# A change to a kernel

A Trainium2 kernel in raw Bass. Each change is traced through the code before it is run; then its result is given, and at the end why.

## The inputs

The reference program's inputs, by name, type and shape:

~~~text
L0_attn_x: float32 [2, 512, 256]
L0_attn_w_qkv: float32 [256, 768]
L0_attn_w_out: float32 [256, 256]
L0_attn_q_gamma: float32 [16]
L0_attn_k_gamma: float32 [16]
L0_ffn_w_gate: float32 [256, 1024]
L0_ffn_w_up: float32 [256, 1024]
L0_ffn_w_down: float32 [1024, 256]
L0_c: float32 [2, 256]
L0_wmod: float32 [256, 1536]
L1_attn_in_proj_w: float32 [512, 256]
L1_attn_gate_proj_w: float32 [512, 256]
L1_attn_out_proj_w: float32 [256, 512]
L1_attn_conv_weight: float32 [512, 4]
L1_attn_conv_bias: float32 [512]
L1_attn_dt_w: float32 [8, 64]
L1_attn_dt_b: float32 [8]
L1_attn_A_log: float32 [8, 64]
L1_attn_B: float32 [8, 64]
L1_attn_C: float32 [8, 64]
L1_attn_D: float32 [8, 64]
L1_ffn_W1: float32 [1024, 256]
L1_ffn_W2: float32 [256, 1024]
L1_ffn_W3: float32 [1024, 256]
L1_c: float32 [2, 256]
L1_wmod: float32 [256, 1536]
~~~

## The kernel

This version passes the check below. Parts that the changes do not touch are left out, as marked.

~~~python
from contextlib import ExitStack
import numpy as np
import concourse.bass as bass
from concourse import mybir
F32 = mybir.dt.float32
R32 = mybir.dt.float32r
I32 = mybir.dt.int32
BF16 = mybir.dt.bfloat16
ALU = mybir.AluOpType
ACT = mybir.ActivationFunctionType
AX = mybir.AxisListType
P = 128
NB, SEQ, D = 2, 512, 256
TT = SEQ // P
DC = D // P
NH, HD = 16, 16
HALF = HD // 2
# ... lines 18 to 20 left out
INNER = 512
KC = INNER // P
SH, SHD = 8, 64
TAPS = 4
SLOT = 64
SHIFT = 3 * HD
HPG = 4
NG = NB * NH // HPG
GPB = NH // HPG
RING = 7
LN_EPS, RMS_EPS = 1e-5, 1e-6
# ... lines 32 to 34 left out
C_ID = 0
C_HAD = C_ID + P
C_MASK = C_HAD + P
C_COS = C_MASK + SEQ
C_SIN = C_COS + TT * HD
# ... lines 40 to 84 stand in the diff
    s += [("ln", 2, 0), ("proj", 0), ("y", 1, 1), ("had",), ("dt", 0), ("ln", 2, 1), ("proj", 1), ("spread", 0), ("dt", 1)]
    s += [("y", 2, 0), ("spread", 1), ("ln", 3, 0)]
    s += gu(3, 0, 0, 4) + [("y", 2, 1)] + gu(3, 0, 4, 7) + [("ln", 3, 1)] + gu(3, 0, 7, 8)
    s += gu(3, 1, 0, 5) + [("y", 3, 0)] + gu(3, 1, 5, 8) + [("y", 3, 1)]
    return s
def products(stage):
# ... lines 91 to 98 stand in the diff
        return [(n, stage[1], j) for j in range(2) for n in ("qT", "kT")]
    if k in ("modT", "mx", "st", "maxT", "oN", "dt"):
        return [stage]
    if k == "pv":
        return []
    if k == "aT":
        return [("aT", stage[1], c) for c in range(DC)]
# ... lines 106 to 116 left out
def adaln_blocks(nc, x, wqkv, wout, gammas, wgu0, wdn0, wmod, cT, wproj, woutp, chan, dtw, dtb, wgu1, w2t, consts, spread_sel, out):
# ... lines 118 to 122 left out
    with ExitStack() as ctx:
        cursor = [(nc.sbuf_base + 31) // 32 * 32]
        def at(name, shape, dt=F32):
            n = int(np.prod(shape[1:])) * (2 if dt == BF16 else 4)
            t = nc.alloc_sbuf_tensor_at(name, shape, dt, offset=cursor[0])
            cursor[0] += (n + 31) // 32 * 32
            return t
        cst = at("cst", [P, C_END])
        sel = at("sel", [P, KC, P], R32)
# ... lines 132 to 135 left out
        neg_a = at("neg_a", [P, KC])
        dtw_s = at("dtw_s", [P, KC, SH])
        dtb_s = at("dtb_s", [SH, 1])
        c_s = at("c_s", [P, 2, DC, NB])
        silu_c = at("silu_c", [P, 2, DC, NB])
        modT = at("modT", [P, 2, 4, DC, NB])
        gates = at("gates", [P, 2, 2, NB, D])
        stats = at("stats", [P, TT, 6])
# ... lines 144 to 152 stand in the diff
        wout_s = at("wout_s", [P, DC, D])
# ... lines 154 to 161 stand in the diff
        hf = at("hf", [P, DC, SEQ])
        yt = at("yt", [P, 2, D])
        area = cursor[0]
        qkp = at("qkp", [P, TT, 2, NH, SLOT], R32)
# ... lines 166 to 174 stand in the diff
        PTc = at("PTc", [P, HPG, SEQ // 2])
        oT = at("oT", [P, SEQ])
        junk = at("junk", [P, 3, SEQ], BF16)
# ... lines 178 to 194 stand in the diff
        pj_hi = at("pj_hi", [P, KC, 2, DC, P], R32)
        pj_lo = at("pj_lo", [P, KC, 2, DC, P], R32)
        wdn_s = at("wdn_s", [P, FC, D])
        woutp_s = at("woutp_s", [P, KC, D])
        w2a = at("w2a", [P, FC, D])
        hidden_at = cursor[0]
        H = at("H", [P, NB, FC, SEQ])
# ... lines 202 to 213 left out
        cursor[0] = hidden_at + NB * FC * SEQ * 4
# ... lines 215 to 227 left out
        ident = cst[:, C_ID:C_ID + P]
# ... lines 229 to 235 left out
        def sem(name):
            return ctx.enter_context(nc.semaphore(name))
        bank_full = [sem(f"bank_full{i}") for i in range(RING)]
        bank_free = [sem(f"bank_free{i}") for i in range(RING)]
        x_in = [sem(f"x_in{b}") for b in range(NB)]
        wq_in, cst_in, wout_in = sem("wq_in"), sem("cst_in"), sem("wout_in")
        wmod_in = [sem("wmod_in0"), sem("wmod_in1")]
        c_in, gam_in, chan_in, sel_in = sem("c_in"), sem("gam_in"), sem("chan_in"), sem("sel_in")
        stage_in = [sem("stage_in0"), sem("stage_in1")]
        wdn_in, woutp_in, w2_in = sem("wdn_in"), sem("woutp_in"), sem("w2_in")
# ... lines 246 to 258 stand in the diff
        conv_begun, xc_done = sem("conv_begun"), sem("xc_done")
        sp_e_done, sp_l_done, dts_done = sem("sp_e_done"), sem("sp_l_done"), sem("dts_done")
        decay_done, skip_done, y_done, comb_done = (
            sem("decay_done"), sem("skip_done"), sem("y_done"), sem("comb_done"))
        w2_mixed = sem("w2_mixed")
        sel_done, rope_done = sem("sel_done"), sem("rope_done")
        def ps(u):
            return bank[place[u][0]]
# ... lines 267 to 269 left out
        def filled(eng, u):
            eng.wait_ge(bank_full[place[u][0]], place[u][1] + 1)
        def read(eng, u):
            eng.wait_ge(bank_free[place[u][0]], place[u][1] + 1)
# ... lines 274 to 277 left out
        def free(ins, u):
            ins.then_inc(bank_free[place[u][0]], 1)
        block = ctx.enter_context(nc.Block())
        NCONST = 5
        @block.sync
        def _(sp):
            xv = x.rearrange("(b t p) d -> b p t d", b=NB, p=P)
            ov = out.rearrange("(b t p) d -> b p t d", b=NB, p=P)
            sp.dma_start(X[:, 0:TT, :], xv[0]).then_inc(x_in[0], 16)
            sp.dma_start(c_s[:], cT).then_inc(c_in, 16)
            sp.dma_start(cst[:], consts).then_inc(cst_in, 16)
            sp.dma_start(wmod_s[:, 0], wmod[:, 0]).then_inc(wmod_in[0], 16)
            sp.dma_start(wq_raw[:], wqkv).then_inc(wq_in, 16)
            sp.dma_start(gam[:], gammas).then_inc(gam_in, 16)
            sp.dma_start(wmod_s[:, 1], wmod[:, 1]).then_inc(wmod_in[1], 16)
            sp.dma_start(X[:, TT:2 * TT, :], xv[1]).then_inc(x_in[1], 16)
# ... lines 294 to 313 stand in the diff
            sp.dma_start(wdn_s[:], wdn0).then_inc(wdn_in, 16)
            sp.wait_ge(x_done, 4)
            sp.dma_start(woutp_s[:], woutp).then_inc(woutp_in, 16)
            sp.dma_start(w2a[:], w2t).then_inc(w2_in, 16)
            for i in range(6, 10):
                stage_load(i)
            for b in range(NB):
                for i in range(TT // 2):
                    sp.wait_ge(x_done, 2 * (2 * 3 + b) + i + 1)
                    sp.dma_start(ov[b][:, 2 * i:2 * i + 2, :], X[:, TT * b + 2 * i:TT * b + 2 * i + 2, :]).then_inc(out_done, 16)
            sp.wait_ge(out_done, 16 * TT)
        @block.gpsimd
        def _(pool):
            g = nc.gpsimd
            chain = [0]
            def link(ins):
                chain[0] += 1
# ... lines 331 to 346 stand in the diff
                    j = i % 4 if i < 4 else i - 6
                    hi_t, lo_t = (gua_hi, gua_lo) if j < 2 else (gub_hi, gub_lo)
                    j = j % 2
                else:
                    hi_t, lo_t, j = pj_hi, pj_lo, i - 4
                pool.wait_ge(stage_in[i % 2], 16 * (i // 2 + 1))
                link(g.tensor_copy(hi_t[:, 2 * j:2 * j + 2], half))
                g.tensor_tensor(lo_t[:, 2 * j:2 * j + 2], half, hi_t[:, 2 * j:2 * j + 2].bitcast(F32), ALU.subtract).then_inc(stage_split, 1)
# ... lines 355 to 364 left out
            def comb(b, k):
                n = KC * b + k
                pool.wait_ge(y_done, n + 1)
                read(pool, ("gt", b, k))
                g.tensor_tensor(gt[b][:, k], yv[:, k % 2], gt[b][:, k], ALU.mult).then_inc(comb_done, 1)
            g.memset(vp[:, :, :, :, HD:32], 0.0).then_inc(pool_consts, 1)
            g.memset(qkp[:, :, :, :, SHIFT:SLOT].bitcast(F32), 0.0).then_inc(pool_consts, 1)
            g.memset(KT[:].bitcast(F32), 0.0).then_inc(pool_consts, 1)
            pool.wait_ge(pool_consts, 3)
            g.memset(vp[:, :, :, :, HD:HD + 1], 1.0).then_inc(pool_consts, 1)
# ... lines 375 to 392 stand in the diff
                    split_stage(3)
            split_stage(4)
            split_stage(5)
# ... lines 396 to 419 left out
        def _(act):
            a = nc.scalar
            chain = [0]
            def link(ins):
                chain[0] += 1
                ins.then_inc(act_chain, 1)
                act.wait_ge(act_chain, chain[0])
            def ln(n, b):
                i, l, k = 2 * n + b, n // 2, 2 * (n % 2)
                read(act, ("modT", l))
                if i:
                    act.wait_ge(h_done, i)
                if n:
                    h_used(act, n - 1, b)
                for c in range(DC):
                    u = ("ln", n, b, c)
                    filled(act, u)
                    sh, sc = modT[:, l, k, c, b:b + 1], modT[:, l, k + 1, c, b:b + 1]
                    a.activation(hf[:, c], ps(u)[:], ACT.Identity, bias=sh, scale=sc)
                    free(a.activation(h_hi[:, b, c], ps(u)[:], ACT.Identity, bias=sh, scale=sc), u)
            def qkv_in(n):
# ... lines 441 to 475 stand in the diff
                for i in range((4, 4, 2)[s]):
                    u = ("st", gr, s, i)
                    filled(act, u)
# ... lines 479 to 482 left out
                    free(a.activation(dst, src, ACT.Exp), u)
            def aT_out(b):
                if b:
                    filled(act, ("y", 0, b - 1, 1))
                for c in range(DC):
                    u = ("aT", b, c)
                    filled(act, u)
                    free(a.copy(aT[:, c], ps(u)[:]), u)
# ... lines 491 to 537 left out
            def spread(b):
# ... lines 539 to 541 left out
                for k in range(KC):
                    n = KC * b + k
                    u = ("spread", b, k)
                    filled(act, u)
# ... lines 546 to 548 left out
                    a.activation(skip[:, k % 2], xc[b][:, k], ACT.Copy, scale=ch[:, k, S_D:S_D + 1]).then_inc(skip_done, 1)
            act.wait_ge(c_in, 16)
            a.activation(silu_c[:], c_s[:], ACT.Silu).then_inc(silu_c_done, 1)
# ... lines 552 to 581 stand in the diff
                    if b == 0 and f == 2:
                        aT_out(1)
                    if f % 4 == 1 and (b or f > 1):
                        n = GB * b + f // 4 - 1
                        absolute(n // GB, n % GB)
                    if b == 0 and f == 6:
                        ln(1, 1)
# ... lines 589 to 608 left out
        def _(dve):
            v = nc.vector
            chain = [0]
            def link(ins):
                chain[0] += 1
                ins.then_inc(dve_chain, 1)
                dve.wait_ge(dve_chain, chain[0])
            def rsqrt(y, x, t):
                link(v.tensor_scalar(y.bitcast(I32), x.bitcast(I32), -0.5, RSQRT_GUESS, ALU.mult, ALU.add))
                for _ in range(3):
                    link(v.tensor_tensor(t, y, y, ALU.mult))
                    link(v.scalar_tensor_tensor(t, t, -0.5, x, ALU.mult, ALU.mult))
                    link(v.scalar_tensor_tensor(y, t, 1.5, y, ALU.add, ALU.mult))
            def ln_stats(n, b):
                i = 2 * n + b
                if n == 0:
                    dve.wait_ge(x_in[b], 16)
                if i:
                    dve.wait_ge(xn_done, i)
                for t in range(TT):
                    last = v.bn_stats(stats[:, t], X[:, TT * b + t])
                link(last)
                for t in range(TT):
                    last = v.bn_aggr(mv[:, t], stats[:, t])
                link(last)
                link(v.tensor_scalar(ln_ve[:], mv[:, :, 1], LN_EPS, None, ALU.add))
                rsqrt(ln_rs[:], ln_ve[:], nt[:, 0:TT])
                if i:
                    filled(dve, ("ln", (i - 1) // 2, (i - 1) % 2, DC - 1))
                for t in range(TT):
                    last = v.tensor_scalar(xn[:, t], X[:, TT * b + t], mv[:, t, 0:1], ln_rs[:, t:t + 1], ALU.subtract, ALU.mult)
                last.then_inc(xn_done, 1)
            def ln_lo(n, b):
                i = 2 * n + b
                read(dve, ("ln", n, b, DC - 1))
                v.tensor_tensor(h_lo[:, b], hf[:], h_hi[:, b].bitcast(F32), ALU.subtract).then_inc(h_done, 1)
# ... lines 645 to 666 stand in the diff
                for w in range(2):
                    s = HD ** -0.5 if w == 0 else 1.0
                    gm = gam[:, w].unsqueeze(1)
                    v.scalar_tensor_tensor(rope_c[:, :, w], cosv, s, gm.broadcast_to([P, TT, HD]), ALU.mult, ALU.mult)
                    for o, g0, sign in ((0, HALF, -1.0), (HALF, 0, 1.0)):
# ... lines 672 to 704 stand in the diff
                        m = TT * h + t + TT * HPG * gr
                        if m >= 3:
                            read(dve, ("mx", (m - 3) // (TT * HPG), (m - 3) // TT % HPG, (m - 3) % TT))
                        free(v.tensor_tensor_reduce(out=junk[:, m % 3, 0:n], in0=ps(u)[:, 0:n], in1=mask[:, SEQ - n:SEQ], scale=1.0,
                                                    scalar=LOWEST, op0=ALU.add, op1=ALU.max,
                                                    accum_out=mx[:, gr % 2, t, h:h + 1]), u)
            def negate(gr):
                u = ("maxT", gr)
                filled(dve, u)
                if gr:
                    dve.wait_ge(shift_in[(gr - 1) % 2], 16 * HPG * ((gr - 1) // 2 + 1))
                free(v.tensor_scalar(negm[:], ps(u)[0:HPG], -1.0, None, ALU.mult), u)
            def pv_out(gr):
                dve.wait_ge(pv_done, 3 * gr + 3)
                if gr:
                    filled(dve, ("oN", gr - 1))
                v.tensor_copy(oT[:], pv_bank[:]).then_inc(pv_free, 1)
            def normalise(gr):
# ... lines 723 to 728 stand in the diff
                    read(dve, ("oN", gr - 1))
                m = ps(u)[:].rearrange("p (t h e) -> p t h e", t=TT, h=HPG)
                link(v.reciprocal(rc[:], m[:, :, :, HD]))
                dst = att[:, :, gb * HPG * HD:(gb + 1) * HPG * HD].rearrange("p t (h d) -> p t h d", d=HD)
                free(v.tensor_tensor(dst, m[:, :, :, 0:HD], rc[:].unsqueeze(3).broadcast_to([P, TT, HPG, HD]), ALU.mult), u)
            def residual(n, b):
                l, k = n // 2, n % 2
                for i in range(TT // 2):
                    u = ("y", n, b, i)
                    filled(dve, u)
                    if 2 * (2 * n + b) + i:
                        dve.wait_ge(x_done, 2 * (2 * n + b) + i)
                    gt_b = gates[:, l, k, b].unsqueeze(1).broadcast_to([P, 2, D])
                    free(v.tensor_tensor(yt[:], ps(u)[:].rearrange("p (t d) -> p t d", t=2), gt_b, ALU.mult), u)
                    read(dve, u)
                    xs = X[:, TT * b + 2 * i:TT * b + 2 * i + 2]
                    v.tensor_tensor(xs, xs, yt[:], ALU.add).then_inc(x_done, 1)
                dve.wait_ge(x_done, 2 * (2 * n + b) + 2)
# ... lines 747 to 791 left out
            def softplus(b):
# ... lines 793 to 802 left out
                v.tensor_tensor(dts[32:32 + SH], sp_c[:], dts[0:SH].bitcast(F32), ALU.subtract).then_inc(dts_done, 1)
            def mix(b):
                for k in range(KC):
# ... lines 806 to 809 left out
                    free(v.scalar_tensor_tensor(drive[:], ps(u)[:], ch[:, k, S_B:S_B + 1], xc[b][:, k], ALU.mult, ALU.mult), u)
                    read(dve, u)
                    if n:
                        dve.wait_ge(y_done, n)
                    link(v.tensor_tensor_scan(state[:], decay[:, k % 2], drive[:], 0.0, ALU.mult, ALU.add))
                    dve.wait_ge(skip_done, n + 1)
                    if n >= 2:
# ... lines 817 to 878 stand in the diff
                for f in range(FC):
                    hidden(1, b, f)
                    if todo:
                        sparsify(*todo.pop(0))
# ... lines 883 to 922 left out
        def _(pe):
            mm, tr = nc.tensor.matmul, nc.tensor.transpose
# ... lines 925 to 928 left out
            def ln(n, b):
                pe.wait_ge(xn_done, 2 * n + b + 1)
                if n == 0 and b == 0:
                    pe.wait_ge(cst_in, 16)
                for c in range(DC):
                    u = ("ln", n, b, c)
                    claim(pe, u)
                    for t in range(TT):
                        last = tr(ps(u)[:, P * t:P * t + P], xn[:, t, P * c:P * c + P], ident)
                    fill(last, u)
            def mod_T(l):
                pe.wait_ge(wmod_in[l], 16)
# ... lines 941 to 962 stand in the diff
                    pe.wait_ge(h_done, b + 1)
                    pe.wait_ge(wq_split, 1)
                for u, o, n in ((("qk", b, t), 0, 2 * D), (("v", b, t), 2 * D, D)):
# ... lines 966 to 971 left out
            def heads(gr):
                b, g4 = gr // GPB, gr % GPB
                pe.wait_ge(qk_split, TT * (b + 1))
                if gr == 0:
                    pe.wait_ge(pool_consts, NCONST)
                for j in range(2):
                    for w, nm in enumerate(("qT", "kT")):
                        u = (nm, gr, j)
                        claim(pe, u)
                        for t in range(TT):
                            h0 = HPG * g4 + 2 * j
                            last = tr(ps(u)[:, P * t:P * t + P], qkp[:, t, w, h0:h0 + 2, :].rearrange("p h e -> p (h e)").bitcast(F32), ident)
                        fill(last, u)
            def score_max(gr, h, t):
# ... lines 986 to 995 stand in the diff
                u = ("maxT", gr)
                read(pe, ("mx", gr, HPG - 1, TT - 1))
                claim(pe, u)
                for t in range(TT):
                    last = tr(ps(u)[0:HPG, P * t:P * t + P], mx[:, gr % 2, t], ident)
                fill(last, u)
            def scores(gr, s, i):
# ... lines 1003 to 1005 left out
                if s == 0 and i == 0:
                    pe.wait_ge(shift_in[w], 16 * HPG * (gr // 2 + 1))
# ... lines 1008 to 1013 left out
            def probs_v(gr, s):
# ... lines 1015 to 1024 left out
                last.then_inc(pv_done, 1)
# ... lines 1026 to 1040 left out
            def down(n, b):
# ... lines 1042 to 1049 left out
                elif n == 2:
                    pe.wait_ge(woutp_in, 16)
                    pe.wait_ge(comb_done, KC * (b + 1))
# ... lines 1053 to 1065 left out
            def gate_up(n, b, f):
# ... lines 1067 to 1070 left out
                hi, lo = (gua_hi, gua_lo) if f < 4 else (gub_hi, gub_lo)
# ... lines 1072 to 1087 left out
            def dt(b):
# ... lines 1089 to 1091 left out
                pe.wait_ge(xc_done, KC * (b + 1))
# ... lines 1093 to 1095 left out
            def spread(b):
                pe.wait_ge(dts_done, b + 1)
                pe.wait_ge(sel_done, 1)
                for k in range(KC):
                    u = ("spread", b, k)
                    claim(pe, u)
                    fill(mm(ps(u)[:], sel[:, k], dts[:], start=True, stop=True), u)
            def hadamard():
                pe.wait_ge(w2_mixed, 1)
                for i in range(FC // 2):
                    u = ("had", i)
                    claim(pe, u)
# ... lines 1108 to 1114 stand in the diff
def shape_constants():
    c = np.zeros((P, C_END), np.float32)
    c[:, C_ID:C_HAD] = np.eye(P, dtype=np.float32)
    i = np.arange(P)
# ... lines 1119 to 1176 left out
~~~

## The check

Each version is built for the chip and then run in the instruction-level simulator with its race detector on. The run must end, and the outputs must be finite and agree with the reference within bounds. A version can fail by a data race, a semaphore race, a deadlock, NaN or inf, wrong values, a read of memory that it has not written, or a refusal by the build. The simulator fills memory that was never written with NaN and refuses most reads of bytes that still belong to an earlier tile.

## Change 1, to the kernel above

~~~diff
--- before.py
+++ after.py
@@ -40,45 +40,36 @@
 C_END = C_SIN + TT * HD
 S_CONV, S_BIAS, S_ALOG, S_B, S_C, S_D, S_END = 0, 4, 5, 6, 7, 8, 9
 def attention_steps(g):
-    last_of_batch = g % GPB == GPB - 1
-    nxt = [] if last_of_batch else [("mx", g + 1, h, t) for h in range(HPG) for t in range(TT)]
-    other = [("qkv", 1, t) for t in range(TT)] if g == GPB - 1 else []
-    steps = []
-    if not last_of_batch:
-        steps.append(("T", g + 1))
-    if g % GPB:
-        steps.append(("oN", g - 1))
-    steps += nxt[:4]
-    nxt = nxt[4:]
+    nxt = [("mx", g + 1, h, t) for h in range(HPG) for t in range(TT)] if g + 1 < NG else []
+    steps = [("oN", g - 1)] if g else []
+    steps += nxt[:6]
+    nxt = nxt[6:]
+    between = {3: [("qkv", 1, 0)], 7: [("qkv", 1, 1)]} if g == 0 else {3: [("qkv", 1, 2)], 7: [("qkv", 1, 3)]} if g == 1 else \
+        {1: [("aT", 0)], 9: [("y", 0, 0)]} if g == GPB else {7: [("ln", 1, 0)]} if g == GPB + 1 else {}
     scores = [("st", g, s, i) for s, n in ((0, 4), (1, 4), (2, 2)) for i in range(n)]
     for i, sc in enumerate(scores):
         steps.append(sc)
-        if i in (3, 7) and other:
-            steps.append(other.pop(0))
+        steps += between.get(i, [])
         if i == 5:
             steps.append(("pv", g, 0))
         if i == 9:
+            if g + 2 < NG:
+                steps.append(("T", g + 2))
             steps.append(("pv", g, 1))
-        take = (len(nxt) + (9 - i)) // (10 - i)
-        steps += nxt[:take]
-        nxt = nxt[take:]
-    if not last_of_batch:
+        elif i % 2 == 0:
+            steps += nxt[:1]
+            nxt = nxt[1:]
+    steps += nxt
+    if g + 1 < NG:
         steps.append(("maxT", g + 1))
-    return steps + [("pv", g, 2)] + other
+    return steps + [("pv", g, 2)]
 def plan():
     def gu(n, b, lo, hi):
         return [("gu", n, b, f) for f in range(lo, hi)]
-    def open_batch(b):
-        return [("T", GPB * b)] + [("mx", GPB * b, h, t) for h in range(HPG) for t in range(TT)] + [("maxT", GPB * b)]
-    s = [("ln", 0, 0), ("modT", 0)] + [("qkv", 0, t) for t in range(TT)] + [("modG", 0), ("modT", 1), ("modG", 1)]
-    s += open_batch(0) + [("ln", 0, 1)]
-    for g in range(GPB):
+    s = [("ln", 0, 0), ("modT", 0)] + [("qkv", 0, t) for t in range(TT)] + [("modT", 1), ("ln", 0, 1), ("gT", 0), ("T", 0), ("gT", 1)]
+    s += [("mx", 0, h, t) for h in range(HPG) for t in range(TT)] + [("maxT", 0), ("T", 1)]
+    for g in range(NG):
         s += attention_steps(g)
-    s += [("oN", GPB - 1)] + open_batch(1) + [("aT", 0), ("y", 0, 0)]
-    for g in range(GPB, NG):
-        s += attention_steps(g)
-        if g == GPB:
-            s += [("ln", 1, 0)]
     s += gu(1, 0, 0, 2) + [("oN", NG - 1)] + gu(1, 0, 2, 3) + [("aT", 1)] + gu(1, 0, 3, 4) + [("y", 0, 1)]
     s += gu(1, 0, 4, 7) + [("ln", 1, 1)] + gu(1, 0, 7, 8)
     s += gu(1, 1, 0, 5) + [("y", 1, 0)] + gu(1, 1, 5, 8)
@@ -91,8 +82,8 @@
     k = stage[0]
     if k == "ln":
         return [("ln", stage[1], stage[2], c) for c in range(DC)]
-    if k == "modG":
-        return [("modG", stage[1], b) for b in range(NB)]
+    if k == "gT":
+        return [("gT", stage[1], w) for w in range(2)]
     if k == "qkv":
         return [("qk",) + stage[1:], ("v",) + stage[1:]]
     if k == "T":
@@ -144,9 +135,11 @@
         mv = at("mv", [P, TT, 2])
         ln_ve = at("ln_ve", [P, TT])
         ln_rs = at("ln_rs", [P, TT])
-        nt = at("nt", [P, 2 * NH])
-        qk_ss = at("qk_ss", [P, 2 * NH])
-        qk_rs = at("qk_rs", [P, 2, 2 * NH])
+        nt = at("nt", [P, TT * 2 * NH])
+        qk_ss = at("qk_ss", [P, TT, 2 * NH])
+        qk_rs = at("qk_rs", [P, TT, 2 * NH])
+        gateT = at("gateT", [P, 2, 2, DC, NB])
+        g_tmp = at("g_tmp", [P, 3, 2, DC, NB])
         X = at("X", [P, NB * TT, D])
         h_hi = at("h_hi", [P, NB, DC, SEQ], R32)
         h_lo = at("h_lo", [P, NB, DC, SEQ], R32)
@@ -154,8 +147,8 @@
         wq_hi = at("wq_hi", [P, DC, 3 * D], R32)
         wq_lo = at("wq_lo", [P, DC, 3 * D], R32)
         w2b_at = cursor[0] - 2 * DC * 3 * D * 4
+        stage_at = cursor[0]
         stage = at("stage", [P, 2, 2, 2, DC, P])
-        gua_at = cursor[0]
         gua_hi = at("gua_hi", [P, FC // 2, 2, DC, P], R32)
         gua_lo = at("gua_lo", [P, FC // 2, 2, DC, P], R32)
         xn = at("xn", [P, TT, D])
@@ -166,9 +159,7 @@
         QT = at("QT", [P, 2, 2, SEQ], R32)
         KT = at("KT", [P, 2, 2, 2, SEQ], R32)
         vp = at("vp", [P, NB, TT, NH, 32])
-        sqt = at("sqt", [P, 2, 2, NH, HD])
-        qn = at("qn", [P, 2, 2, NH, HD])
-        rr = at("rr", [P, 2, 2, NH, HD])
+        rot = at("rot", [P, 2, NH, HD])
         early = cursor[0]
         PTa = at("PTa", [P, HPG, SEQ])
         PTb = at("PTb", [P, HPG, SEQ])
@@ -178,17 +169,18 @@
         mx = at("mx", [P, 2, TT, HPG])
         negm = at("negm", [HPG, SEQ], R32)
         rc = at("rc", [P, TT, HPG])
+        att_at = cursor[0]
         att = at("att", [P, TT, D])
+        aT_at = cursor[0]
         aT = at("aT", [P, DC, SEQ])
-        cursor[0] = early
-        wmod_s = at("wmod_s", [P, 2, DC, 6 * D])
-        g_abs = at("g_abs", [P, 2, D])
-        g_neg = at("g_neg", [P, 2, D])
-        g_sgn = at("g_sgn", [P, 2, D])
-        silu_cb = at("silu_cb", [P, 2, DC, NB, P])
-        sel_raw = g_sgn[:].rearrange("p k d -> p (k d)").rearrange("p (k m) -> p k m", k=KC)
-        cursor[0] = gua_at
-        wq_raw = at("wq_raw", [P, DC, 3 * D])
+        wmod_s = nc.alloc_sbuf_tensor_at("wmod_s", [P, 2, DC, 6 * D], F32, offset=early)
+        g_cols = nc.alloc_sbuf_tensor_at("g_cols", [P, 2, DC, NB, P], F32, offset=att_at)
+        sel_raw = nc.alloc_sbuf_tensor_at("sel_raw", [P, KC, P], F32, offset=aT_at)
+        wq_raw = nc.alloc_sbuf_tensor_at("wq_raw", [P, DC, 3 * D], F32, offset=stage_at)
+        cursor[0] = stage_at
+        sq = at("sq", [P, TT, 2, NH, HD])
+        qn = at("qn", [P, TT, 2, NH, HD])
+        rr = at("rr", [P, TT, 2, NH, HD])
         cursor[0] = area
         gub_hi = at("gub_hi", [P, FC // 2, 2, DC, P], R32)
         gub_lo = at("gub_lo", [P, FC // 2, 2, DC, P], R32)
@@ -246,13 +238,12 @@
         shift_in = [sem("shift_in0"), sem("shift_in1")]
         out_done = sem("out_done")
         pool_consts, pool_chain, dve_chain, act_chain = sem("pool_consts"), sem("pool_chain"), sem("dve_chain"), sem("act_chain")
-        silu_c_done, silu_cb_done, gate_rows = sem("silu_c_done"), sem("silu_cb_done"), sem("gate_rows")
+        silu_c_done, gateT_done, g_cols_done = sem("silu_c_done"), sem("gateT_done"), sem("g_cols_done")
         wq_split_hi, wq_split = sem("wq_split_hi"), sem("wq_split")
         stage_split = sem("stage_split")
         xn_done, h_done = sem("xn_done"), sem("h_done")
-        sq_done, cos_done, roped, qk_high, qk_split = (
-            sem(n) for n in ("sq_done", "cos_done", "roped", "qk_high", "qk_split"))
-        qT_out, kT_out_dve, kT_out_act = sem("qT_out"), sem("kT_out_dve"), sem("kT_out_act")
+        sq_done, cos_done, roped, scaled, qk_high, qk_split = (
+            sem(n) for n in ("sq_done", "cos_done", "roped", "scaled", "qk_high", "qk_split"))
         causal_done, pv_done, pv_free = (
             sem(n) for n in ("causal_done", "pv_done", "pv_free"))
         abs_done, abs_used, sparse_done, x_done = sem("abs_done"), sem("abs_used"), sem("sparse_done"), sem("x_done")
@@ -294,20 +285,25 @@
             sp.dma_start(ch[:], chan).then_inc(chan_in, 16)
             sp.dma_start(dtw_s[:], dtw).then_inc(chan_in, 16)
             sp.dma_start(dtb_s[:], dtb).then_inc(chan_in, 16)
-            sp.dma_start(sel_raw, spread_sel).then_inc(sel_in, 16)
+            sp.dma_start(sel_raw[:], spread_sel).then_inc(sel_in, 16)
             sp.dma_start(wout_s[:], wout).then_inc(wout_in, 16)
             def stage_load(i):
                 src = wgu0[:, 2 * i:2 * i + 2] if i < 4 else wproj[:, 2 * (i - 4):2 * (i - 4) + 2] if i < 6 else wgu1[:, 2 * (i - 6):2 * (i - 6) + 2]
                 if i >= 2:
                     sp.wait_ge(stage_split, i - 1)
                 sp.dma_start(stage[:, i % 2], src).then_inc(stage_in[i % 2], 16)
-            for i in range(4):
-                stage_load(i)
             for g in range(NG):
                 read(sp, ("maxT", g))
                 for h in range(HPG):
                     row = SHIFT + SLOT * (h % 2)
                     sp.dma_start(QT[row:row + 1, g % 2, h // 2, :].bitcast(F32), negm[h:h + 1, :].bitcast(F32)).then_inc(shift_in[g % 2], 16)
+                if g == GPB:
+                    sp.wait_ge(qk_split, NB * TT)
+                    stage_load(0)
+                    stage_load(1)
+                if g == GPB + 2:
+                    stage_load(2)
+                    stage_load(3)
             stage_load(4)
             stage_load(5)
             filled(sp, ("st", NG - 1, 2, 1))
@@ -331,16 +327,24 @@
                 ins.then_inc(pool_chain, 1)
                 pool.wait_ge(pool_chain, chain[0])
             def rope(n):
-                t, s = n % TT, n % 2
+                t = n % TT
                 read(pool, ("qk", n // TT, t))
                 if n == 0:
                     pool.wait_ge(rope_done, 1)
+                else:
+                    pool.wait_ge(roped, n)
                 for lo, hi in ((0, HALF), (HALF, 0)):
                     tab = rope_s[:, t, :, lo:lo + HALF].unsqueeze(2).broadcast_to([P, 2, NH, HALF])
-                    last = g.tensor_tensor(sqt[:, s, :, :, lo:lo + HALF], qn[:, s, :, :, hi:hi + HALF], tab, ALU.mult)
+                    last = g.tensor_tensor(rot[:, :, :, lo:lo + HALF], qn[:, t, :, :, hi:hi + HALF], tab, ALU.mult)
                 link(last)
                 pool.wait_ge(cos_done, n + 1)
-                g.tensor_tensor(rr[:, s], rr[:, s], sqt[:, s], ALU.add).then_inc(roped, 1)
+                g.tensor_tensor(rr[:, t], rr[:, t], rot[:], ALU.add).then_inc(roped, 1)
+            def gate_columns(l):
+                pool.wait_ge(gateT_done, l + 1)
+                if l:
+                    filled(pool, ("gT", l - 1, 1))
+                g.tensor_copy(g_cols[:],
+                              gateT[:, l].unsqueeze(4).broadcast_to([P, 2, DC, NB, P])).then_inc(g_cols_done, 1)
             def split_stage(i):
                 half = stage[:, i % 2]
                 if i < 4 or i >= 6:
@@ -375,18 +379,18 @@
             g.memset(qkp[:, :, 1, :, SHIFT:SHIFT + 1].bitcast(F32), 1.0).then_inc(pool_consts, 1)
             for n in range(TT):
                 rope(n)
-            split_stage(0)
-            split_stage(1)
+            gate_columns(0)
+            gate_columns(1)
             for gr in range(NG):
                 for s, n in ((0, 4), (1, 4), (2, 2)):
                     for i in range(n):
                         causal(gr, s, i)
-                    if gr == GPB - 1 and s:
-                        rope(TT + s - 1)
-                if gr == GPB - 1:
-                    rope(2 * TT - 2)
-                    rope(2 * TT - 1)
-                if gr == NG - 2:
+                    if (gr, s) in ((0, 2), (1, 0), (1, 1), (1, 2)):
+                        rope(TT + gr + s if gr else TT)
+                if gr == GPB + 1:
+                    split_stage(0)
+                    split_stage(1)
+                if gr == GPB + 2:
                     for j in range(2):
                         filled(pool, ("kT", NG - 1, j))
                     split_stage(2)
@@ -441,35 +445,37 @@
                 b, t = n // TT, n % TT
                 u, v = ("qk", b, t), ("v", b, t)
                 filled(act, u)
-                if n >= 2:
-                    act.wait_ge(roped, n - 1)
-                a.activation(sqt[:, n % 2].rearrange("p a h d -> p (a h d)"), ps(u)[:], ACT.Square).then_inc(sq_done, 1)
+                if b:
+                    act.wait_ge(roped, n - TT + 1)
+                a.activation(sq[:, t].rearrange("p a h d -> p (a h d)"), ps(u)[:], ACT.Square).then_inc(sq_done, 1)
+                free(a.copy(qn[:, t].rearrange("p a h d -> p (a h d)"), ps(u)[:]), u)
                 filled(act, v)
                 if n == 0:
                     act.wait_ge(pool_consts, NCONST)
                 free(a.copy(vp[:, b, t, :, 0:HD], ps(v)[:, 0:D].rearrange("p (h d) -> p h d", d=HD)), v)
             def qk_hi(n):
                 t = n % TT
-                act.wait_ge(roped, n + 1)
+                act.wait_ge(scaled, n + 1)
                 if n == TT:
                     filled(act, ("kT", GPB - 1, 1))
-                a.copy(qkp[:, t, :, :, 0:HD], rr[:, n % 2])
-                a.copy(qkp[:, t, 0, :, 2 * HD:3 * HD], rr[:, n % 2, 0])
-                a.copy(qkp[:, t, 1, :, HD:2 * HD], rr[:, n % 2, 1]).then_inc(qk_high, 1)
+                a.copy(qkp[:, t, :, :, 0:HD], rr[:, t])
+                a.copy(qkp[:, t, 0, :, 2 * HD:3 * HD], rr[:, t, 0])
+                a.copy(qkp[:, t, 1, :, HD:2 * HD], rr[:, t, 1]).then_inc(qk_high, 1)
+            def gates_out(l):
+                for w in range(2):
+                    u = ("gT", l, w)
+                    filled(act, u)
+                    free(a.copy(gates[:, l, w].rearrange("p b d -> p (b d)"), ps(u)[:]), u)
             def heads_out(gr):
                 if gr >= 2:
-                    act.wait_ge(pv_done, 3 * (gr - 1))
+                    filled(act, ("st", gr - 2, 2, 1))
                 for j in range(2):
-                    u = ("qT", gr, j)
+                    u, w = ("qT", gr, j), ("kT", gr, j)
                     filled(act, u)
                     free(a.copy(QT[:, gr % 2, j], ps(u)[:]), u)
-                if gr == 0:
-                    act.wait_ge(pool_consts, NCONST)
-                for j in range(2):
-                    u = ("kT", gr, j)
-                    filled(act, u)
-                    a.copy(KT[0:SLOT, gr % 2, j, 0], ps(u)[0:SLOT])
-                    free(a.copy(KT[SLOT:P, gr % 2, j, 1], ps(u)[SLOT:P]), u)
+                    filled(act, w)
+                    a.copy(KT[0:SLOT, gr % 2, j, 0], ps(w)[0:SLOT])
+                    free(a.copy(KT[SLOT:P, gr % 2, j, 1], ps(w)[SLOT:P]), w)
             def exps(gr, s):
                 if gr:
                     act.wait_ge(pv_done, 3 * (gr - 1) + s + 1)
@@ -552,30 +558,31 @@
             act.wait_ge(wq_in, 16)
             a.copy(wq_hi[:], wq_raw[:]).then_inc(wq_split_hi, 1)
             ln(0, 0)
-            for n in range(TT + 2):
-                if n < TT:
-                    qkv_in(n)
-                if n >= 2:
-                    qk_hi(n - 2)
+            for n in range(TT):
+                qkv_in(n)
+            qk_hi(0)
+            qk_hi(1)
+            ln(0, 1)
+            qk_hi(2)
+            qk_hi(3)
+            gates_out(0)
             heads_out(0)
-            ln(0, 1)
+            gates_out(1)
+            heads_out(1)
             for gr in range(NG):
-                if gr % GPB < GPB - 1:
-                    heads_out(gr + 1)
                 for s in range(3):
                     exps(gr, s)
-                    if gr == GPB - 1:
-                        qkv_in(TT + s)
-                        if s:
-                            qk_hi(TT + s - 1)
-                if gr == GPB - 1:
-                    qkv_in(2 * TT - 1)
-                    qk_hi(2 * TT - 2)
-                    qk_hi(2 * TT - 1)
-                    heads_out(GPB)
-                    aT_out(0)
-                if gr == GPB:
-                    ln(1, 0)
+                    if gr < 2 and s < 2:
+                        qkv_in(TT + 2 * gr + s)
+                    if gr == 2 and s < 2:
+                        qk_hi(TT + 2 * s)
+                        qk_hi(TT + 2 * s + 1)
+                    if gr == GPB and s == 0:
+                        aT_out(0)
+                    if gr == GPB + 1 and s == 1:
+                        ln(1, 0)
+                if gr + 2 < NG:
+                    heads_out(gr + 2)
             for b in range(NB):
                 for f in range(FC):
                     gu(1, b, f)
@@ -645,22 +652,17 @@
             def mod_out(l):
                 u = ("modT", l)
                 filled(dve, u)
-                m = ps(u)[:, 0:16].rearrange("p (k c b) -> p k c b", k=4, c=DC)
-                v.tensor_copy(modT[:, l, 0:4:2], m[:, 0:4:2])
-                free(v.tensor_scalar(modT[:, l, 1:4:2], m[:, 1:4:2], 1.0, None, ALU.add), u)
-            def gates_out(l):
-                for b in range(NB):
-                    if l or b:
-                        dve.wait_ge(gate_rows, NB * l + b)
-                    u = ("modG", l, b)
-                    filled(dve, u)
-                    gv = ps(u)[:].rearrange("p (k d) -> p k d", k=2)
-                    v.tensor_scalar(g_abs[:], gv, 0.25, None, ALU.max)
-                    v.tensor_scalar(g_neg[:], gv, -1.0, 0.25, ALU.mult, ALU.max)
-                    free(v.tensor_scalar(g_sgn[:], gv, 0.0, 2.0, ALU.is_ge, ALU.mult), u)
-                    read(dve, u)
-                    link(v.tensor_tensor(g_abs[:], g_abs[:], g_neg[:], ALU.max))
-                    v.scalar_tensor_tensor(gates[:, l, :, b], g_sgn[:], -1.0, g_abs[:], ALU.add, ALU.mult).then_inc(gate_rows, 1)
+                m = ps(u)[:, 0:24].rearrange("p (k c b) -> p k c b", k=6, c=DC)
+                v.tensor_copy(modT[:, l, 0:4:2], m[:, 0:6:3])
+                v.tensor_scalar(modT[:, l, 1:4:2], m[:, 1:6:3], 1.0, None, ALU.add)
+                gv = m[:, 2:6:3]
+                v.tensor_scalar(g_tmp[:, 0], gv, 0.25, None, ALU.max)
+                v.tensor_scalar(g_tmp[:, 1], gv, -1.0, 0.25, ALU.mult, ALU.max)
+                free(v.tensor_scalar(g_tmp[:, 2], gv, 0.0, 2.0, ALU.is_ge, ALU.mult), u)
+                read(dve, u)
+                link(v.tensor_tensor(g_tmp[:, 0], g_tmp[:, 0], g_tmp[:, 1], ALU.max))
+                v.scalar_tensor_tensor(gateT[:, l], g_tmp[:, 2], -1.0, g_tmp[:, 0], ALU.add, ALU.mult).then_inc(gateT_done, 1)
+                dve.wait_ge(gateT_done, l + 1)
             def rope_tables():
                 dve.wait_ge(gam_in, 16)
                 dve.wait_ge(cst_in, 16)
@@ -672,33 +674,37 @@
                         gs = gam[:, w, g0:g0 + HALF].unsqueeze(1).broadcast_to([P, TT, HALF])
                         last = v.scalar_tensor_tensor(rope_s[:, :, w, o:o + HALF], sinv[:, :, o:o + HALF], s * sign, gs, ALU.mult, ALU.mult)
                 last.then_inc(rope_done, 1)
-            def rms_stats(n):
+            def rms_cos(n):
+                b, t = n // TT, n % TT
                 dve.wait_ge(sq_done, n + 1)
-                link(v.tensor_reduce(qk_ss[:], sqt[:, n % 2].rearrange("p a h d -> p (a h) d"), AX.X, ALU.add))
-                link(v.tensor_scalar(qk_ss[:], qk_ss[:], 1.0 / HD, RMS_EPS, ALU.mult, ALU.add))
-                rsqrt(qk_rs[:, n % 2], qk_ss[:], nt[:])
-            def rms_rope(n):
-                b, t, s = n // TT, n % TT, n % 2
-                u = ("qk", b, t)
-                if n >= 2:
-                    dve.wait_ge(qk_split, n - 1)
-                rs = qk_rs[:, s].unsqueeze(2).broadcast_to([P, 2 * NH, HD])
-                free(v.tensor_tensor(qn[:, s].rearrange("p a h d -> p (a h) d"), ps(u)[:].rearrange("p (h d) -> p h d", d=HD),
-                                rs, ALU.mult), u)
-                read(dve, u)
+                link(v.tensor_reduce(qk_ss[:, t], sq[:, t].rearrange("p a h d -> p (a h) d"), AX.X, ALU.add))
+                read(dve, ("qk", b, t))
                 if n == 0:
                     dve.wait_ge(rope_done, 1)
                 tab = rope_c[:, t].unsqueeze(2).broadcast_to([P, 2, NH, HD])
-                v.tensor_tensor(rr[:, s], qn[:, s], tab, ALU.mult).then_inc(cos_done, 1)
+                if b:
+                    dve.wait_ge(qk_split, n - TT + 1)
+                v.tensor_tensor(rr[:, t], qn[:, t], tab, ALU.mult).then_inc(cos_done, 1)
+            def rms_scale(b, lo, hi):
+                x = qk_ss[:, lo:hi].rearrange("p t h -> p (t h)")
+                y = qk_rs[:, lo:hi].rearrange("p t h -> p (t h)")
+                link(v.tensor_scalar(x, x, 1.0 / HD, RMS_EPS, ALU.mult, ALU.add))
+                rsqrt(y, x, nt[:, 0:(hi - lo) * 2 * NH])
+                for t in range(lo, hi):
+                    dve.wait_ge(roped, TT * b + t + 1)
+                    q = rr[:, t].rearrange("p a h d -> p (a h) d")
+                    v.tensor_tensor(q, q, qk_rs[:, t].unsqueeze(2).broadcast_to([P, 2 * NH, HD]), ALU.mult).then_inc(scaled, 1)
             def qk_lo(n):
-                t, s = n % TT, n % 2
+                t = n % TT
                 dve.wait_ge(qk_high, n + 1)
-                v.tensor_tensor(qkp[:, t, 0, :, HD:2 * HD], rr[:, s, 0], qkp[:, t, 0, :, 0:HD].bitcast(F32), ALU.subtract)
-                v.tensor_tensor(qkp[:, t, 1, :, 2 * HD:3 * HD], rr[:, s, 1], qkp[:, t, 1, :, 0:HD].bitcast(F32),
+                v.tensor_tensor(qkp[:, t, 0, :, HD:2 * HD], rr[:, t, 0], qkp[:, t, 0, :, 0:HD].bitcast(F32), ALU.subtract)
+                v.tensor_tensor(qkp[:, t, 1, :, 2 * HD:3 * HD], rr[:, t, 1], qkp[:, t, 1, :, 0:HD].bitcast(F32),
                                 ALU.subtract).then_inc(qk_split, 1)
-            def maxima(gr):
+            def maxima(gr, lo=0, hi=HPG * TT):
                 for h in range(HPG):
                     for t in range(TT):
+                        if not lo <= TT * h + t < hi:
+                            continue
                         u = ("mx", gr, h, t)
                         n = P * (t + 1)
                         filled(dve, u)
@@ -723,6 +729,8 @@
                 u = ("oN", gr)
                 gb = gr % GPB
                 filled(dve, u)
+                if gr == 0:
+                    filled(dve, ("gT", 1, 1))
                 if gr == GPB:
                     filled(dve, ("aT", 0, DC - 1))
                 if gr:
@@ -817,62 +825,59 @@
                         dve.wait_ge(comb_done, n - 1)
                     v.scalar_tensor_tensor(yv[:, k % 2], state[:], ch[:, k, S_C:S_C + 1], skip[:, k % 2], ALU.mult, ALU.add).then_inc(y_done, 1)
             ln_stats(0, 0)
-            dve.wait_ge(silu_c_done, 1)
-            v.tensor_copy(silu_cb[:].rearrange("p l c b m -> p (l c b) m"),
-                          silu_c[:].rearrange("p l c b -> p (l c b)").unsqueeze(2).broadcast_to([P, 2 * DC * NB, P])).then_inc(silu_cb_done, 1)
             dve.wait_ge(wq_split_hi, 1)
             v.tensor_tensor(wq_lo[:], wq_raw[:], wq_hi[:].bitcast(F32), ALU.subtract).then_inc(wq_split, 1)
             mod_out(0)
             ln_lo(0, 0)
             rope_tables()
-            rms_stats(0)
-            for n in range(1, TT + 3):
-                if n < TT:
-                    rms_stats(n)
-                if n >= 3:
-                    qk_lo(n - 3)
-                if n <= TT:
-                    rms_rope(n - 1)
-                if n == TT + 1:
-                    ln_stats(0, 1)
+            ln_stats(0, 1)
+            rms_cos(0)
+            rms_cos(1)
+            rms_scale(0, 0, 2)
+            rms_cos(2)
+            rms_cos(3)
+            qk_lo(0)
+            qk_lo(1)
+            rms_scale(0, 2, 4)
+            mod_out(1)
+            qk_lo(2)
+            ln_lo(0, 1)
+            qk_lo(3)
             dve.wait_ge(sel_in, 16)
-            v.tensor_copy(sel[:], sel_raw).then_inc(sel_done, 1)
-            dve.wait_ge(sel_done, 1)
-            gates_out(0)
-            mod_out(1)
-            gates_out(1)
-            dve.wait_ge(gate_rows, 2 * NB)
+            v.tensor_copy(sel[:], sel_raw[:]).then_inc(sel_done, 1)
             maxima(0)
             negate(0)
-            ln_lo(0, 1)
             for gr in range(NG):
-                if gr % GPB:
+                if gr:
                     normalise(gr - 1)
-                if gr % GPB < GPB - 1:
-                    maxima(gr + 1)
+                if gr == GPB + 1:
+                    ln_stats(1, 0)
+                if gr + 1 < NG:
+                    maxima(gr + 1, 0, 4)
+                    if gr == 2:
+                        rms_scale(1, 0, TT)
+                    maxima(gr + 1, 4, 8)
+                    if gr == 1:
+                        rms_cos(TT + 2)
+                    if gr == 2:
+                        qk_lo(TT)
+                        qk_lo(TT + 1)
+                    maxima(gr + 1, 8, 11)
+                    if gr == 0:
+                        rms_cos(TT)
+                        rms_cos(TT + 1)
+                    if gr == 1:
+                        rms_cos(TT + 3)
+                    if gr == 2:
+                        qk_lo(TT + 2)
+                        qk_lo(TT + 3)
+                    if gr == GPB + 1:
+                        ln_lo(1, 0)
+                    maxima(gr + 1, 11, 16)
                     negate(gr + 1)
                     pv_out(gr)
-                if gr == GPB - 1:
-                    rms_stats(TT)
-                    rms_rope(TT)
-                    rms_stats(TT + 1)
-                    rms_rope(TT + 1)
-                    pv_out(gr)
-                    qk_lo(TT)
-                    rms_stats(TT + 2)
-                    rms_rope(TT + 2)
-                    qk_lo(TT + 1)
-                    rms_stats(TT + 3)
-                    rms_rope(TT + 3)
-                    qk_lo(TT + 2)
-                    qk_lo(TT + 3)
-                    normalise(gr)
-                    maxima(GPB)
-                    negate(GPB)
-                    residual(0, 0)
-                if gr == GPB:
-                    ln_stats(1, 0)
-                    ln_lo(1, 0)
+                    if gr == GPB:
+                        residual(0, 0)
             pv_out(NG - 1)
             todo = []
             for b in range(NB):
@@ -941,22 +946,22 @@
                 pe.wait_ge(silu_c_done, 1)
                 u = ("modT", l)
                 claim(pe, u)
-                for ki, kind in enumerate((0, 1, 3, 4)):
+                for kind in range(6):
                     for c in range(DC):
-                        o = 2 * (DC * ki + c)
+                        o = 2 * (DC * kind + c)
                         for kc in range(DC):
                             last = mm(ps(u)[:, o:o + NB], wmod_s[:, l, kc, D * kind + P * c:D * kind + P * c + P],
                                       silu_c[:, l, kc], start=kc == 0, stop=kc == DC - 1)
                 fill(last, u)
-            def mod_G(l):
-                pe.wait_ge(silu_cb_done, 1)
-                for b in range(NB):
-                    u = ("modG", l, b)
+            def gates_T(l):
+                pe.wait_ge(g_cols_done, l + 1)
+                for w in range(2):
+                    u = ("gT", l, w)
                     claim(pe, u)
-                    for ki, kind in enumerate((2, 5)):
-                        for kc in range(DC):
-                            last = mm(ps(u)[:, D * ki:D * ki + D], silu_cb[:, l, kc, b], wmod_s[:, l, kc, D * kind:D * kind + D],
-                                      start=kc == 0, stop=kc == DC - 1)
+                    for b in range(NB):
+                        for c in range(DC):
+                            o = D * b + P * c
+                            last = tr(ps(u)[:, o:o + P], g_cols[:, w, c, b], ident)
                     fill(last, u)
             def qkv(b, t):
                 if t == 0:
@@ -986,10 +991,9 @@
                 u = ("mx", gr, h, t)
                 claim(pe, u)
                 s = gr % 2
-                if h == 0 and t == 0:
-                    read(pe, ("qT", gr, 1))
-                    read(pe, ("kT", gr, 0))
-                    read(pe, ("kT", gr, 1))
+                if h % 2 == 0 and t == 0:
+                    read(pe, ("qT", gr, h // 2))
+                    read(pe, ("kT", gr, h // 2))
                 fill(mm(ps(u)[:, 0:P * (t + 1)], QT[:, s, h // 2, P * t:P * t + P], KT[:, s, h // 2, h % 2, 0:P * (t + 1)],
                         start=True, stop=True), u)
             def max_T(gr):
@@ -1108,7 +1112,7 @@
                     for c in range(2):
                         last = mm(ps(u)[:, D * c:D * c + D], had, w2b[:, 2 * i + c], start=True, stop=True)
                     fill(last, u)
-            run = {"ln": ln, "modT": mod_T, "modG": mod_G, "qkv": qkv, "T": heads, "mx": score_max, "maxT": max_T, "st": scores, "pv": probs_v,
+            run = {"ln": ln, "modT": mod_T, "gT": gates_T, "qkv": qkv, "T": heads, "mx": score_max, "maxT": max_T, "st": scores, "pv": probs_v,
                    "oN": out_T, "aT": att_T, "y": down, "gu": gate_up, "proj": proj, "dt": dt, "spread": spread, "had": hadamard}
             for s in stages:
                 run[s[0]](*s[1:])
~~~

### Trace

1. The hunks in order.
 - `attention_steps`/`plan`: new order of PE stages; `T` moves two groups ahead; `qkv(1,t)`, `aT(0)`, `y(0,0)`, `ln(1,0)` go inside groups. This sets the bank order.
 - `products`: `modG` becomes `gT`, two units per layer.
 - SBUF: `nt`, `qk_ss`, `qk_rs` grow; `gateT`, `g_tmp` are new; `rot` replaces `sqt`/`qn`/`rr` in the area; `wmod_s`, `g_cols`, `sel_raw`, `wq_raw`, `sq`, `qn`, `rr` become aliases.
 - Semaphores: `gateT_done`, `g_cols_done`, `scaled` in; `silu_cb_done`, `gate_rows`, `qT_out` and kin out.
 - SP: stage loads 0 to 3 move to g=4 and g=6. Pool: `rope`, `gate_columns`, split times.
 - ACT: `qkv_in` also copies `qn`; `qk_hi`, `gates_out`, `heads_out`, main order.
 - DVE: `mod_out`, `rms_cos`, `rms_scale`, `qk_lo`, split `maxima`, main order.
 - PE: `mod_T` with six kinds, `gates_T`, waits of `score_max`.

2. Aliases at `stage_at`. `stage`, `gua_hi`, `gua_lo` are 8192 bytes each; `sq`, `qn`, `rr` are 4·2·16·16·4 = 8192 each, so they coincide pairwise. Does `wq_raw` (6144 bytes, over `sq`) still have readers when Square writes? PE's `pe.wait_ge(wq_split, 1)` precedes the fill that ACT waits on, so no. Do stage loads hit a live `sq`? `sp.wait_ge(qk_split, NB * TT)` needs all eight `qk_lo`, which follow every reduce and every use of `rr`. Closed.

3. Aliases at `early`. Offsets: PTa 0, PTb 8192, PTc 16384, oT 20480, junk 22528, mx 25600, negm 25728, rc 27776, att 27840, aT 31936. `wmod_s` covers 24576 bytes and overlaps part of `junk`; DVE runs `mod_out(1)`, which waits for modT 1, before `maxima(0)`. `g_cols` (4096) equals `att`; `normalise(0)` has `filled(dve, ("gT", 1, 1))`. `sel_raw` is read by DVE before any normalise, hence before aT is written. `early` drops from area+86016 to area+75776, so H (area+53248 to area+86016) now meets PTa/PTb; those H writes follow gate-up fills issued after the last `pv`. The tensors of lines 215 to 227 are left out, so their overlap is not judged.

4. Gates. `mod_T` fills columns 0 to 23 and `m` reads 24. `m[:, 2:6:3]` picks kinds 2 and 5. Is the Pool copy legal? Both operands are SBUF, with four free dims; the source's first three merge. A transpose of columns that repeat `gateT` gives every row the gate at `D * b + P * c`; `gates[:, l, w]` has that order. `gate_columns(1)` waits for gT(0,1) before overwriting `g_cols`. Closed.

5. RMS path. In batch 1, `qkv_in(4)` waits roped ≥ 1, after the reads of `sq[:,0]` and `qn[:,0]`; `rms_cos(4)` waits qk_split ≥ 1 before writing `rr[:,0]`. `rope` waits `roped, n` before reusing `rot`. `rms_scale` waits for roped and links `qk_rs`. Scaling after rotation is linear, so values hold. Closed.

6. Opening, bank use. Line groups 106 to 122, 267 to 269 and 274 to 277, which hold the placement and `claim`, are left out. The printed form is `bank = place[u][0]`, use `place[u][1]`, RING = 7, a fixed assignment; stage order taken round seven banks is the natural reading, and a unit then needs the one seven earlier freed. Numbering: ln 0-1, modT0 2, qk/v 3-10, modT1 11, ln 12-13, gT0 14-15, T0 16-19, gT1 20-21, mx0 22-37, maxT0 38, T1 39-42. Unit 21 needs 14, freed by `gates_out(0)`, which ACT runs before `heads_out(0)`; unit 45 needs maxT0, freed by `negate(0)` before `maxima(1)`. No stall.

7. Groups 0 to 2. Eleven maxima are issued up to score 8 (six, then one after scores 0, 2, 4, 6, 8) and five after score 9; DVE's break at 11 matches. Can T(4) in group 2, waiting qk_split 8, block? DVE runs `qk_lo(6)`, `qk_lo(7)` after `maxima(3, 8, 11)`, and ACT supplies them after `exps(2,1)`; both need only earlier PE work. `rope(7)` needs cos_done 8 from `rms_cos(7)`, after mx 10 and qkv(1,3), also earlier. Closed.

8. Group 4. After score 1 comes aT(0), two units. The seventh unit after aT c=0 is score 5; ACT frees aT in `aT_out(0)` after scores 0 to 3, so that passes.
 After score 9 comes `("y", 0, 0)`, then `("T", 6)`, then `pv`, which has no unit, then mx(5) 11 to 15. With y i=0 at position p: y i=1 is p+1, T(6) is p+2 to p+5, mx 11 is p+6, mx 12 is p+7. So mx 12 takes the bank of y i=0.
 Who frees that y? Only `residual(0, 0)` on DVE: `free(v.tensor_tensor(yt[:], ps(u)...), u)`. Where does DVE reach it? In order: `maxima(gr + 1, 11, 16)`, `negate(gr + 1)`, `pv_out(gr)`, then `if gr == GPB: residual(0, 0)`.
 DVE waits in `maxima` for `filled` of mx 12, and PE waits in `claim` of mx 12 for the free of y i=0. The Trainium skill's architecture page gives each engine its own instruction stream, synchronising only through semaphores; neither stream can step over its wait. Nothing else frees y. This is a cycle.

9. Could another engine break it? ACT can finish `heads_out(6)` and free T(6), but those are other banks. `negate(5)` needs maxT(5), itself after mx 15 on PE; `pv_out(4)` needs pv(4,2), later still. So the cycle does not depend on timing.

10. Remaining places. In group 5, ln(1,0) follows score 7, and ACT's `ln(1, 0)` follows `exps(5,1)`, which consumes score 7; this is in order, but depends on `residual(0,0)`. SP's stage loads 2 and 3 at g=6 wait for Pool's splits at gr=5; no cycle. `split_stage(2)` waits for kT(7) before writing over `qkp`.

11. Weighing: the aliases and value paths that could be traced close. The stall in group 4 is met on every schedule if banks follow stage order, the one point read from a form and not from a printed line. The forecast is a deadlock between PE's claim for mx(5) number 12 and DVE's late `residual(0, 0)`.

Verdict before the run: it deadlocks (chance of passing: 14 in 100).

### Result

The version deadlocked.

~~~text
DeadlockException: Deadlock detected!
simulate(): machine quiescent with 29 timeline(s) still parked — deadlock:
  core 0 I-1775: parked on SemWait { wait: SyncWait { sync_type: semaphore, id: 106, ant_name: Some("bank_full6"), wait_mode: sem_ge_imm, wait_value: Some(30), wait_reg: None }, receive_overhead_ns: 11 }
  core 0 I-185: parked on SemWait { wait: SyncWait { sync_type: semaphore, id: 110, ant_name: Some("bank_free3"), wait_mode: sem_ge_imm, wait_value: Some(31), wait_reg: None }, receive_overhead_ns: 0 }
  core 0 I-3447: parked on SemWait { wait: SyncWait { sync_type: semaphore, id: 113, ant_name: Some("bank_free6"), wait_mode: sem_ge_imm, wait_value: Some(29), wait_reg: None }, receive_overhead_ns: 29 }
  core 0 I-399: parked on SemWait { wait: SyncWait { sync_type: semaphore, id: 111, ant_name: Some("bank_free4"), wait_mode: sem_ge_imm, wait_value: Some(32), wait_reg: None }, receive_overhead_ns: 35 }
[cut]
~~~

## Trying a fix

Step 8 found it. By step 6's numbering, y(0,0,0) is unit 202 and mx 12 is 209, both bank 6: `bank_free6` ≥ 29 is likely PE's claim, `bank_full6` ≥ 30 DVE's `filled`. The list is cut. `residual(0, 0)` must precede `maxima(gr + 1, 11, 16)`.

~~~diff
--- before.py
+++ after.py
@@ -874,9 +874,9 @@
                     if gr == GPB + 1:
                         ln_lo(1, 0)
+                    if gr == GPB:
+                        residual(0, 0)
                     maxima(gr + 1, 11, 16)
                     negate(gr + 1)
                     pv_out(gr)
-                    if gr == GPB:
-                        residual(0, 0)
             pv_out(NG - 1)
             todo = []
~~~

DVE now consumes both y units after mx 10 and before mx 11, the order in which PE issues them. Their claims need scores 5 and 6, freed by `exps(4, 1)`, so no new cycle appears. Group 5 already puts `ln_lo(1, 0)` before its last maxima. The main risk is a hidden overlap: `early` moved down by 10240 bytes, and the tensors of lines 215 to 227 are left out. A pass is more likely than not. Chance of passing: 77 in 100.

The patched version passed the check.

The run confirms that the stall is gone and no second fault shows in the simulator; the patched version was not run on a chip. The patch cures the fault and keeps PE's new order. In group 4, DVE's last five maxima now stand behind the residual. "Must precede `maxima(gr + 1, 11, 16)`" is too strong: preceding the wait for mx 12 suffices, since mx 11 reuses score 9's bank.

## Why change 1 failed

The deciding rule is that in-order streams joined only by semaphores must free a bank before they wait for its next use. It follows from the order of the printed DVE and PE streams and from the Trainium skill's architecture page, which gives each engine its own stream and joins the streams only by semaphores. Before the change, the plan issued y before `attention_steps(4)`, and DVE ran the residual before `maxima(5)`. A chip would hang too (not run).

The trace in hindsight. The forecast of a deadlock was right, and by the real cause; step 8 decided it.

Steps 6 and 8 rested on placement and `claim` lines that were left out. The values in the message equal the count for a ring of seven in stage order, and the passing run agrees with that reading. Step 3 left the overlap with the tensors of the omitted lines unjudged; the patched version keeps every allocation of the change, so the check accepts them there. The trace named no second fault, and the run showed none.

To carry over. When a producer's stage order over a fixed ring of banks is changed, number the units and check that the consumer frees a unit before it waits for the unit one ring length later in that order, or for anything that the producer issues after that one.
